# A change to a kernel

A Trainium2 kernel in Tile for eight cores. Each change is traced through the code before it is run; then its result is given, and at the end why.

## The inputs

From the reference program:

~~~python
kernel_name = 'mk_conv_attn_hybrid_d2_conv_nchw256_8f0463'
~~~

The reference program's inputs, by name, type and shape, before any split over the cores:

~~~text
x: bfloat16 [8, 256, 32, 32]
L0_conv_q_w: bfloat16 [256, 256]
L0_conv_kv_w: bfloat16 [512, 256]
L0_conv_proj_w: bfloat16 [256, 256]
L0_conv_proj_b: bfloat16 [256]
L0_conv_norm_w: bfloat16 [256]
L0_conv_norm_b: bfloat16 [256]
L0_conv_global_tokens: bfloat16 [256]
L0_conv_ln1_w: bfloat16 [1]
L0_conv_ln1_b: bfloat16 [1]
L0_conv_gqk_w: bfloat16 [512, 256]
L0_conv_gqk_b: bfloat16 [512]
L0_conv_dconv_w: bfloat16 [4, 256, 1, 3, 3]
L0_conv_dconv_b: bfloat16 [4, 256]
L1_attn_Wq: bfloat16 [256, 256]
L1_attn_bq: bfloat16 [256]
L1_attn_Wk: bfloat16 [256, 256]
L1_attn_bk: bfloat16 [256]
L1_attn_Wv: bfloat16 [256, 256]
L1_attn_bv: bfloat16 [256]
L1_ffn_Wr: bfloat16 [256, 8]
L1_ffn_br: bfloat16 [8]
L1_ffn_W1: bfloat16 [8, 256, 256]
L1_ffn_b1: bfloat16 [8, 256]
L1_ffn_g1: bfloat16 [8, 256]
L1_ffn_be1: bfloat16 [8, 256]
L1_ffn_m1: bfloat16 [8, 256]
L1_ffn_v1: bfloat16 [8, 256]
L1_ffn_W2: bfloat16 [8, 256, 256]
L1_ffn_b2: bfloat16 [8, 256]
L1_ffn_g2: bfloat16 [8, 256]
L1_ffn_be2: bfloat16 [8, 256]
L1_ffn_m2: bfloat16 [8, 256]
L1_ffn_v2: bfloat16 [8, 256]
L1_ffn_Wo: bfloat16 [8, 256, 256]
L1_ffn_bo: bfloat16 [8, 256]
~~~

## The kernel

This version passes the check below. Parts that the changes do not touch are left out, as marked.

~~~python
from contextlib import ExitStack
import concourse.tile as tile
import concourse.bass as bass
from concourse import mybir
F = mybir.dt.float32
B = mybir.dt.bfloat16
ACT = mybir.ActivationFunctionType
ALU = mybir.AluOpType
AX = mybir.AxisListType
ET = mybir.EngineType
NK = 1426
NKP = 1440
LOFF = [0, 1024, 1280, 1401]
LDIM = [32, 16, 11, 5]
POFF = [0, 1156, 1480, 1649]
PTOT = 1698
def input_shard_spec():
    return {"x": (("core_a", "core_b", "hbm"), None, None, None)}
def kernel(tc, ins, outs):
    nc = tc.nc
    V, S, G, T = nc.vector, nc.scalar, nc.gpsimd, nc.tensor
    SC0 = 32 ** -0.5
    SC1 = 256 ** -0.5
    LIM = 36.0
    PRI = 600
    with tc.sbuf_pool(name="sb", bufs=1) as sb, tc.sbuf_pool(name="wk", bufs=3) as wk, ExitStack() as ctx, ExitStack() as ctx_ps, tc.tile_pool(name="dr", bufs=1, space=bass.MemoryType.DRAM) as dr:
        at_ctx = tc.sbuf_pool(name="at", bufs=1)
        at = at_ctx.__enter__()
        tmp_ctx = tc.sbuf_pool(name="tmp", bufs=1)
        tmp = tmp_ctx.__enter__()
        def mk(shape, dt, name):
            return sb.tile(shape, dt, name=name)
        def ma(shape, dt, name):
            return at.tile(shape, dt, name=name)
        def mt(shape, dt, name):
            return tmp.tile(shape, dt, name=name)
        def load(eng, shape, src, name, mk=mk):
            t = mk(shape, B, name)
            eng.dma_start(out=t[:], in_=src)
            return t
        def loadt(eng, shape, src, name):
            return load(eng, shape, src, name, mt)
        x = ma([128, 2, 1024], B, "x")
        xin = ins["x"][0].rearrange("(a p) h w -> a p (h w)", p=128)
        ln1b = load(nc.gpsimd, [128, 1], ins["L0_conv_ln1_b"].rearrange("(a c) -> a c", a=1).to_broadcast([128, 1]), "ln1b")
        nc.sync.dma_start(out=x[:, 0, :], in_=xin[0])
        nc.scalar.dma_start(out=x[:, 1, :], in_=xin[1])
        kvw = loadt(nc.sync, [128, 4, 256], ins["L0_conv_kv_w"].rearrange("(a p) c -> p a c", p=128), "kvw")
        qw = loadt(nc.scalar, [128, 2, 256], ins["L0_conv_q_w"].rearrange("(a p) c -> p a c", p=128), "qw")
        dwv = mk([128, 2, 36], B, "dwv")
        for a in range(2):
            (nc.sync, nc.scalar)[a].dma_start(out=dwv[:, a, :].rearrange("p (l t) -> p l t", l=4),
                                in_=ins["L0_conv_dconv_w"].rearrange("l (a p) o kh kw -> a p l (o kh kw)", p=128)[a])
        dcr = load(nc.sync, [4, 256], ins["L0_conv_dconv_b"][:, :], "dcr")
        nw = load(nc.sync, [128, 2], ins["L0_conv_norm_w"].rearrange("(a p) -> p a", p=128), "nw")
        projw = loadt(nc.sync, [128, 2, 256], ins["L0_conv_proj_w"].rearrange("(a p) c -> p a c", p=128), "projw")
        wq = load(nc.sync, [128, 2, 256], ins["L1_attn_Wq"].rearrange("(a p) c -> p a c", p=128), "wq")
        wkk = load(nc.sync, [128, 2, 256], ins["L1_attn_Wk"].rearrange("(a p) c -> p a c", p=128), "wkk")
        wv = load(nc.sync, [128, 2, 256], ins["L1_attn_Wv"].rearrange("(a p) c -> p a c", p=128), "wv")
        nb = load(nc.sync, [128, 2], ins["L0_conv_norm_b"].rearrange("(a p) -> p a", p=128), "nb")
        projb = load(nc.sync, [1, 256], ins["L0_conv_proj_b"].rearrange("(a c) -> a c", a=1), "projb")
        bq = load(nc.sync, [128, 2], ins["L1_attn_bq"].rearrange("(a p) -> p a", p=128), "bq")
        bv = load(nc.sync, [1, 256], ins["L1_attn_bv"].rearrange("(a c) -> a c", a=1), "bv")
        br = load(nc.sync, [1, 8], ins["L1_ffn_br"].rearrange("(a c) -> a c", a=1), "br")
        gqkw = mt([128, 2, 2, 256], B, "gqkw")
        gqkb = mk([128, 2, 2], B, "gqkb")
        for a in range(2):
            for hh in range(4):
                r0 = (a * 4 + hh) * 64
                nc.sync.dma_start(out=gqkw[32 * hh:32 * hh + 32, a, :, :],
                                  in_=ins["L0_conv_gqk_w"][r0:r0 + 64, :].rearrange("(t j) c -> j t c", t=2))
                nc.sync.dma_start(out=gqkb[32 * hh:32 * hh + 32, a, :],
                                  in_=ins["L0_conv_gqk_b"][r0:r0 + 64].rearrange("(t j) -> j t", t=2))
        prm = mt([8, 10, 256], B, "prm")
        for i, k in enumerate(["b1", "g1", "be1", "m1", "v1", "b2", "g2", "be2", "m2", "v2"]):
            nc.sync.dma_start(out=prm[:, i, :], in_=ins["L1_ffn_" + k][:, :])
        wr = load(nc.sync, [128, 2, 8], ins["L1_ffn_Wr"].rearrange("(a p) e -> p a e", p=128), "wr")
        bo = load(nc.sync, [8, 256], ins["L1_ffn_bo"][:, :], "bo")
        w1 = load(nc.sync, [128, 8, 2, 256], ins["L1_ffn_W1"].rearrange("e (a p) h -> p e a h", p=128), "w1")
        w2 = load(nc.sync, [128, 8, 2, 256], ins["L1_ffn_W2"].rearrange("e (a p) h -> p e a h", p=128), "w2")
        wo = load(nc.sync, [128, 8, 2, 256], ins["L1_ffn_Wo"].rearrange("e (a p) h -> p e a h", p=128), "wo")
        eps5 = mk([128, 1], F, "eps5")
        V.memset(eps5[:], 1e-5)
        eps3 = mk([128, 1], F, "eps3")
        V.memset(eps3[:], 1e-3)
        gm = mk([128, 16, 8], F, "gm")
        G.memset(gm[:], 0.125)
        G.affine_select(out=gm[:], in_=gm[:], compare_op=ALU.is_ge, fill=0.0, base=0,
                        pattern=[[-8, 16], [0, 8]], channel_multiplier=1)
        G.affine_select(out=gm[:], in_=gm[:], compare_op=ALU.is_ge, fill=0.0, base=7,
                        pattern=[[8, 16], [0, 8]], channel_multiplier=-1)
        ident = mk([128, 128], B, "ident")
        identf = mk([128, 128], F, "identf")
        for t in (ident, identf):
            V.memset(t[:], 0.0)
            G.affine_select(out=t[:], in_=t[:], compare_op=ALU.not_equal, fill=1.0, base=0,
                            pattern=[[-1, 128]], channel_multiplier=1)
        i32 = mk([128, 32], B, "i32")
        for g in range(4):
            V.tensor_copy(i32[32 * g:32 * g + 32, :], ident[32 * g:32 * g + 32, 32 * g:32 * g + 32])
        kp = mt([128, 4, PTOT], B, "kp")
        for l in range(4):
            d = LDIM[l]
            w = d + 2
            v = kp[:, :, POFF[l]:POFF[l] + w * w]
            rows = v.rearrange("p m (y x) -> p m y x", x=w)
            G.memset(rows[:, :, 0:w:w - 1, :], 0.0)
            G.memset(v[:, :, w - 1:w - 1 + w * (d + 1)].rearrange("p m (y x) -> p m y x", x=w)[:, :, :, 0:2], 0.0)
        pk = mk([128, 4, 256], B, "pk")
        V.memset(pk[:], -1.0 / 256)
        for c in range(4):
            G.affine_select(out=pk[32 * c:32 * c + 32], in_=pk[32 * c:32 * c + 32], compare_op=ALU.not_equal,
                            fill=1.0 - 1.0 / 256, base=-(c % 2) * 128, pattern=[[-32, 4], [1, 256]],
                            channel_multiplier=-1)
        ones32 = mk([128, 32], B, "ones32")
# ... lines 116 to 118 left out
        X = mt([128, 4, NKP], B, "X")
# ... lines 120 to 135 left out
        gl = mk([128, 1], F, "gl")
        with tc.manual_schedule(engines={ET.Activation}):
            S.activation(gl[:], ln1b[:], ACT.Gelu)
            tbl = S.preload_act_table_set("natural_log_exp_and_others")
        def after_tbl(i):
            tc.add_manual_dep(i.ins, tbl.ins.name, mybir.DependencyInfo(
                mybir.DependencyClass.NoSync, mybir.DependencyReason.DATA), reason="act table")
            return i
        def rsqrt(out, in_, eps, tmp):
            after_tbl(S.activation(tmp, in_, ACT.Ln, bias=eps))
            S.activation(out, tmp, ACT.Exp, scale=-0.5)
        xn = mt([128, 2, 1024], B, "xn")
        qT = ma([128, 2, 1024], B, "qT")
        khat = ma([128, 2, NKP], B, "khat")
        vhat = ma([128, 11, 256], B, "vhat")
        att = ma([128, 2, 1024], B, "att")
        msb = mk([128, 2, 256], B, "msb")
        xb = ma([128, 8, 256], F, "xb")
        wvT = mk([128, 2, 256], B, "wvT")
        amat = mk([128, 2, 256], B, "amat")
        qb = mk([128, 2], F, "qb")
        bvb = mk([128, 256], F, "bvb")
        brb = mk([128, 8], F, "brb")
        c1 = mk([128, 2, 2, 8], F, "c1")
        with tc.psum_pool(name="pa", bufs=6, reuse_waits="tile") as pa, \
                tc.psum_pool(name="pm", bufs=2, reuse_waits="tile") as pm_:
            def ps(dt=F):
                return pa.tile([128, 512], dt, name="mm")
            def pq(dt=F):
                return pm_.tile([128, 512], dt, name="mi")
            ei = [0]
            def evac(out, in_):
                ei[0] += 1
                if ei[0] % 5 in (0, 2):
                    V.tensor_copy(out, in_)
                else:
                    S.copy(out, in_)
            st = mk([128, 2, 2, 6], F, "st")
            mv = mk([128, 2, 2], F, "mv")
            for a in range(2):
                for i in range(2):
                    V.bn_stats(st[:, a, i, :], x[:, a, 512 * i:512 * i + 512])
                V.bn_aggr(mv[:, a, :], st[:, a].rearrange("p i s -> p (i s)"))
            ex = mk([128, 2, 2], F, "ex")
            V.tensor_copy(ex[:, 0, :], mv[:, :, 0])
            V.tensor_tensor(ex[:, 1, :], mv[:, :, 0], mv[:, :, 0], ALU.mult)
            V.tensor_tensor(ex[:, 1, :], ex[:, 1, :], mv[:, :, 1], ALU.add)
            gp = ps()
            T.matmul(gp[:, 0:4], gm[:].rearrange("p a b -> p (a b)"), ex[:].rearrange("p a b -> p (a b)"),
                     start=True, stop=True)
            gs = mk([128, 4], F, "gs")
            V.tensor_copy(gs[:], gp[:, 0:4])
            gv = mk([128, 2], F, "gv")
            V.tensor_tensor(gv[:], gs[:, 0:2], gs[:, 0:2], ALU.mult)
            V.tensor_tensor(gv[:], gs[:, 2:4], gv[:], ALU.subtract)
            grs = mk([128, 2], F, "grs")
            rsqrt(grs[:], gv[:], eps5[:], gv[:])
            gnm = mk([128, 2], F, "gnm")
            V.scalar_tensor_tensor(gnm[:], gs[:, 0:2], -1.0, grs[:], ALU.mult, ALU.mult)
            for a in range(2):
                xn_last = V.tensor_scalar(xn[:, a, :], x[:, a, :], grs[:, a:a + 1], gnm[:, a:a + 1], ALU.mult, ALU.add)
            behind_xn = ExitStack()
            behind_xn.enter_context(tc.issue_after(xn_last.ins))
            pjT = mt([128, 2, 256], B, "pjT")
            pjp = mt([128, 2, 8, 32], B, "pjp")
            xt = mt([128, 8, 256], B, "xt")
            def misc_xt():
                for t in range(4):
                    p = pq(B)
                    for k in range(4):
                        T.transpose(p[:, 128 * k:128 * k + 128], x[:, k % 2, 256 * t + 128 * (k // 2):256 * t + 128 * (k // 2) + 128], ident[:])
                    S.copy(xt[:, 2 * t:2 * t + 2, :].rearrange("p t c -> p (t c)"), p[:])
            misc_xt()
            kvwT = mt([128, 2, 512], B, "kvwT")
            qwT = mt([128, 2, 256], B, "qwT")
            for kc in range(2):
                p = ps(B)
                for m in range(4):
                    T.transpose(p[:, 128 * m:128 * m + 128], kvw[:, m, 128 * kc:128 * kc + 128], ident[:])
                S.copy(kvwT[:, kc, :], p[:])
            for kc in range(2):
                p = ps(B)
                for m in range(2):
                    T.transpose(p[:, 128 * m:128 * m + 128], qw[:, m, 128 * kc:128 * kc + 128], ident[:])
                S.copy(qwT[:, kc, :].rearrange("p (h d) -> p d h", h=8),
                       p[:, 0:256].rearrange("p (d h) -> p d h", h=8))
            dv4 = dwv[:].rearrange("p a (l t) -> p a l t", l=4)
            V.tensor_scalar(dv4[:, :, :, 4:5], dv4[:, :, :, 4:5], 1.0, None, ALU.add)
            dg = mt([128, 72, 32], B, "dg")
            for l in range(4):
                for a in range(2):
                    o = a * 36 + l * 9
                    V.tensor_tensor(dg[:, o:o + 9, :], i32[:].unsqueeze(1).to_broadcast([128, 9, 32]),
                                    dwv[:, a, 9 * l:9 * l + 9].unsqueeze(2).to_broadcast([128, 9, 32]), ALU.mult)
            p = pq()
            for c in range(4):
                for g in range(4):
                    o = (c % 2) * 128 + g * 32
                    T.matmul(p[32 * c:32 * c + 32, 4 * g:4 * g + 4], dcr[0:4, o:o + 32], ident[0:4, 0:4],
                             start=True, stop=True, tile_position=(0, 32 * c), skip_group_check=True)
            dcbf = mk([128, 4, 4], F, "dcbf")
            V.tensor_copy(dcbf[:].rearrange("p g l -> p (g l)"), p[:, 0:16])
            nws = mk([128, 2], F, "nws")
            V.tensor_scalar(nws[:], nw[:], SC0, None, ALU.mult)
            behind_xn.close()
            xp = mt([128, 2, 402], B, "xp")
            xv = x[:].rearrange("p a (y x) -> p (a y) x", x=32)
            def add(o, a, b):
                G.tensor_tensor(o, a, b, ALU.add)
            def pool11(o, i, sl):
                mid, ends = sl(o, 1, 10, 1), sl(o, 0, 11, 10)
                add(mid, sl(i, 2, 27, 3), sl(i, 3, 28, 3))
                add(mid, mid, sl(i, 4, 29, 3))
                add(mid, mid, sl(i, 5, 30, 3))
                add(ends, sl(i, 0, 30, 29), sl(i, 1, 31, 29))
                add(ends, ends, sl(i, 2, 32, 29))
                G.tensor_scalar(ends, ends, 4.0 / 3, 0.0, ALU.mult, ALU.add)
            def pool5(o, i, h, sl):
                lo, mid, hi = sl(o, 0, 2, 1), sl(o, 2, 3, 1), sl(o, 3, 5, 1)
                add(lo, sl(h, 0, 4, 3), sl(h, 1, 5, 3))
                add(lo, lo, sl(h, 2, 6, 3))
                add(lo, lo, sl(i, 6, 13, 6))
                add(hi, sl(h, 10, 14, 3), sl(h, 11, 15, 3))
                add(hi, hi, sl(h, 12, 16, 3))
                add(hi, hi, sl(i, 19, 26, 6))
                add(mid, sl(h, 6, 7, 1), sl(h, 7, 8, 1))
                add(mid, mid, sl(h, 8, 9, 1))
                add(mid, mid, sl(h, 9, 10, 1))
                G.tensor_scalar(mid, mid, 7.0 / 8, 0.0, ALU.mult, ALU.add)
            def slx(t, a, b, s):
                return t[:, :, a:b:s]
            def sly(t, a, b, s):
                return t[:, :, a:b:s, :]
            h2s = mt([128, 64, 16], F, "h2s")
            o2 = mt([128, 2, 16, 16], F, "o2")
            h11 = mt([128, 64, 11], F, "h11")
            o11 = mt([128, 2, 11, 11], F, "o11")
            h5 = mt([128, 64, 5], F, "h5")
            h5p = mt([128, 2, 16, 5], F, "h5p")
            o5 = mt([128, 2, 5, 5], F, "o5")
            add(h2s[:], xv[:, :, 0:32:2], xv[:, :, 1:32:2])
            h2v = h2s[:].rearrange("p (a y) x -> p a y x", a=2)
# ... lines 278 to 284 left out
            grl = mk([128, 3, 2], F, "grl")
            for i, n in enumerate((4, 16, 49)):
                V.tensor_scalar(grl[:, i, :], grs[:], 1.0 / n, None, ALU.mult)
            for i, (t, off, d) in enumerate(((o2, 0, 16), (o11, 256, 11), (o5, 377, 5))):
                for a in range(2):
                    G.tensor_scalar(xp[:, a, off:off + d * d], t[:, a].rearrange("p i j -> p (i j)"),
                                    grl[:, i, a:a + 1], gnm[:, a:a + 1], ALU.mult, ALU.add)
            def padded(l, m):
                d = LDIM[l]
                return kp[:, m, POFF[l]:POFF[l] + (d + 2) * (d + 2)].rearrange("p (y x) -> p y x", x=d + 2)
            for n in range(2):
                for m in range(4):
                    p = ps()
                    for kc in range(2):
                        T.matmul(p[:], kvwT[:, kc, 128 * m:128 * m + 128], xn[:, kc, 512 * n:512 * n + 512],
                                 start=kc == 0, stop=kc == 1)
                    evac(padded(0, m)[:, 1 + 16 * n:17 + 16 * n, 1:33], p[:].rearrange("p (y x) -> p y x", x=32))
            for m in range(2):
                for n in range(2):
# ... lines 304 to 307 left out
                    if n:
                        V.tensor_scalar(qT[:, m, 512 * n:512 * n + 512], p[:], nws[:, m:m + 1], None, ALU.mult)
                    else:
                        S.activation(qT[:, m, 512 * n:512 * n + 512], p[:], ACT.Copy, scale=nws[:, m:m + 1])
            fg = [True]
            PS = [ps]
            def conv_taps(l, y0, ny, pg, t0, t1):
                d = LDIM[l]
                for tap in range(t0, t1):
                    dy, dx = tap // 3, tap % 3
                    for c in range(4):
                        for g in pg:
                            T.matmul(pg[g][32 * c:32 * c + 32, 0:ny * d],
                                     dg[32 * g:32 * g + 32, (c % 2) * 36 + l * 9 + tap, :],
                                     padded(l, c)[32 * g:32 * g + 32, y0 + dy:y0 + dy + ny, dx:dx + d],
                                     start=tap == 0, stop=tap == 8, tile_position=(32 * g, 32 * c))
                if t1 < 9:
                    return
                for g in pg:
                    o = LOFF[l] + y0 * d
                    if not fg[0] or g % 2:
                        V.tensor_scalar(X[:, g, o:o + ny * d], pg[g][:, 0:ny * d], dcbf[:, g, l:l + 1], None, ALU.add)
                    else:
                        S.activation(X[:, g, o:o + ny * d], pg[g][:, 0:ny * d], ACT.Identity, bias=dcbf[:, g, l:l + 1])
            def conv_items(l, y0, ny, gs_, step):
                pg = {}
                def piece(t0):
                    if t0 == 0:
                        for g in gs_:
                            pg[g] = PS[0]()
                    conv_taps(l, y0, ny, pg, t0, t0 + step)
                return [lambda t0=t0: piece(t0) for t0 in range(0, 9, step)]
            def conv(l, y0, ny):
                for f in conv_items(l, y0, ny, range(4), 9):
                    f()
            kc_ = mt([128, 2, NKP], B, "kc_")
            sq = mt([128, 2, NKP], B, "sq")
            rk = mt([128, NKP], B, "rk")
            lnk = mt([128, 512], F, "lnk")
            vst = mk([128, 12, 6], F, "vst")
            vmv = mk([128, 12, 2], F, "vmv")
            vraw = mt([128, 12, 256], B, "vraw")
            xl = mt([128, 4, 4, 32], B, "xl")
            vrs = mk([128, 12], F, "vrs")
            vln = mk([128, 12], F, "vln")
            def kv_k(n0, n1, ms=(0, 1)):
                w = n1 - n0
                for m in ms:
                    p = PS[0]()
                    for g in range(4):
                        T.matmul(p[:, 0:w], pk[0:64, g, 128 * m:128 * m + 128], X[0:64, g, n0:n1],
                                 start=g == 0, stop=g == 3)
                    if fg[0] and m:
                        S.copy(kc_[:, m, n0:n1], p[:, 0:w])
                    else:
                        V.tensor_copy(kc_[:, m, n0:n1], p[:, 0:w])
                    eng = V if fg[0] else G
                    eng.tensor_tensor(sq[:, m, n0:n1], kc_[:, m, n0:n1], kc_[:, m, n0:n1], ALU.mult)
            def kv_v(j):
                p = PS[0]()
                for g in range(4):
                    if j < 11:
                        lhs = X[64:128, g, 128 * j:128 * j + 128]
                    else:
                        lhs = xl[64:128, g].rearrange("p r k -> p (r k)")
                    T.matmul(p[:, 0:256], lhs, pk[64:128, g, :], start=g == 0, stop=g == 3)
                if fg[0]:
                    S.copy(vraw[:, j, :], p[:, 0:256])
                else:
                    V.tensor_copy(vraw[:, j, :], p[:, 0:256])
                V.bn_stats(vst[:, j, :], vraw[:, j, :])
                V.bn_aggr(vmv[:, j, :], vst[:, j, :])
            def kv_r(n0, n1):
                w = n1 - n0
                p = PS[0]()
                for m in range(2):
                    T.matmul(p[:, 0:w], avg[:], sq[:, m, n0:n1], start=m == 0, stop=m == 1)
                rsqrt(rk[:, n0:n1], p[:, 0:w], eps5[:], lnk[:, 0:w])
                for m in range(2):
                    V.tensor_tensor(khat[:, m, n0:n1], kc_[:, m, n0:n1], rk[:, n0:n1], ALU.mult)
            after_v = [None]
            def kv_vr(j0, j1):
                rsqrt(vrs[:, j0:j1], vmv[:, j0:j1, 1], eps5[:], vln[:, j0:j1])
                for j in range(j0, min(j1, 11)):
                    after_v[0] = G.tensor_scalar(vhat[:, j, :], vraw[:, j, :], vrs[:, j:j + 1], 0.0, ALU.mult, ALU.add)
            def misc_pj():
                for a in range(2):
                    G.tensor_copy(pjp[:, a], projw[:, a, :].rearrange("p (w h) -> p h w", h=8))
                for kc in range(2):
                    p = pq(B)
                    for m in range(2):
                        T.transpose(p[:, 128 * m:128 * m + 128],
                                    pjp[:, m, 4 * kc:4 * kc + 4, :].rearrange("p h w -> p (h w)"), ident[:])
                        T.transpose(p[:, 256 + 128 * m:384 + 128 * m], wv[:, m, 128 * kc:128 * kc + 128], ident[:])
                    S.copy(pjT[:, kc, :], p[:, 0:256])
                    S.copy(wvT[:, kc, :], p[:, 256:512])
            def misc_am():
                for m in range(2):
                    p = pq()
                    for a in range(2):
                        T.matmul(p[:, 0:256], wq[:, a, 128 * m:128 * m + 128], wkk[:, a, :], start=a == 0, stop=a == 1)
                    S.copy(amat[:, m, :], p[:, 0:256])
                    p = pq()
                    for a in range(2):
                        T.matmul(p[:, 0:1], wkk[:, a, 128 * m:128 * m + 128], bq[:, a:a + 1], start=a == 0, stop=a == 1)
                    V.tensor_copy(qb[:, m:m + 1], p[:, 0:1])
                p = pq()
                T.matmul(p[:, 0:256], onesrow[:], bv[:], start=True, stop=True)
                S.copy(bvb[:], p[:, 0:256])
                p = pq()
                T.matmul(p[:, 0:8], onesrow[:], br[:], start=True, stop=True)
                V.tensor_copy(brb[:], p[:, 0:8])
            misc_pj()
            misc_am()
            def kv_pooled(m):
                p = PS[0]()
                for kc in range(2):
                    T.matmul(p[:, 0:402], kvwT[:, kc, 128 * m:128 * m + 128], xp[:, kc, :], start=kc == 0, stop=kc == 1)
                for l in range(1, 4):
                    d = LDIM[l]
                    o = LOFF[l] - 1024
                    S.copy(padded(l, m)[:, 1:d + 1, 1:d + 1], p[:, o:o + d * d].rearrange("p (y x) -> p y x", x=d))
            conv(0, 0, 16)
            kv_k(0, 512)
            for j in range(4):
                kv_v(j)
            kv_r(0, 512)
            kv_vr(0, 4)
            qmx = mk([128, 1], F, "qmx")
            V.tensor_reduce(qmx[:], qT[:].rearrange("p m n -> p (m n)"), AX.X, ALU.max, apply_absolute_value=True)
            p = pq()
            T.transpose(p[0:1, 0:128], qmx[:], identf[:])
            qm1 = mk([1, 1], F, "qm1")
            V.tensor_reduce(qm1[:], p[0:1, 0:128], AX.X, ALU.max)
            qok = mk([1, 1], F, "qok")
            V.tensor_scalar(qok[:], qm1[:], LIM / (16.0 * 32 ** 0.5), None, ALU.is_le)
            p = pq()
            T.matmul(p[:, 0:1], onesrowf[:], qok[:], start=True, stop=True)
            qokb = mk([128, 1], F, "qokb")
            V.tensor_copy(qokb[:], p[:, 0:1])
            hm = mk([128, 4], F, "hm")
            V.tensor_scalar(hm[:], bm[:, 0:128:32], qokb[:], None, ALU.mult)
            qM = ma([128, 2, 4, 1024], B, "qM")
            for m in range(2):
                for h in range(4):
                    (V, G)[m].tensor_scalar(qM[:, m, h, :], qT[:, m, :], hm[:, h:h + 1], 0.0, ALU.mult, ALU.add)
            for m in range(4):
                kv_pooled(m)
            conv(0, 16, 16)
            s8 = [mk([8, 256], F, "s8%d" % L) for L in range(2)]
            for L in range(2):
                rsqrt(s8[L][:], prm[:, 5 * L + 4, :], eps3[0:8, :], s8[L][:])
        pS = ctx_ps.enter_context(tc.psum_pool(name="pS", bufs=2, reuse_waits="tile"))
        pN = ctx_ps.enter_context(tc.psum_pool(name="pN", bufs=1, reuse_waits="tile"))
        pb = ctx_ps.enter_context(tc.psum_pool(name="pb", bufs=2, reuse_waits="tile"))
        def pq(dt=F):
            return pb.tile([128, 512], dt, name="bg")
        fg[0] = False
        PS[0] = pq
        pk0 = [mt([128, 512], F, "kvw"), mt([128, 512], F, "kvwT")]
        pk1, pk2 = mt([128, 2, 512], F, "h2s"), mt([128, 2, 512], F, "xn")
        part = [[pk0[0][:], pk0[1][:]], [pk1[:, 0, :], pk1[:, 1, :]], [pk2[:, 0, :], pk2[:, 1, :]]]
        def scores0(qh, quad, j, i):
            q0 = 512 * qh
            if j == 11:
                if i:
                    return []
                s = pS.tile([128, 2, 512], F, name="S")
                T.matmul(s[:, 0, :], kbd[:, quad, :], qT[:, quad, q0:q0 + 512], start=True, stop=True)
                return [s]
            s = pS.tile([128, 2, 512], F, name="S")
            for h in (2 * i, 2 * i + 1):
                T.matmul(s[:, h % 2, :], khat[:, quad, 128 * j:128 * j + 128], qM[:, quad, h, q0:q0 + 512],
                         start=True, stop=True)
            return [s]
        def attention(blocks):
            steps = [(qh, quad, j, j0, j1) for qh, quad, j0, j1 in blocks for j in range(j0, j1)]
            nsp = scores0(*steps[0][:3], 0) + scores0(*steps[0][:3], 1)
            for i, (qh, quad, j, j0, j1) in enumerate(steps):
                sp = nsp
                pp = [wk.tile([128, 2, 512], B, name="P", bufs=6) for _ in sp]
# ... lines 489 to 497 left out
                if j == j0:
                    num = pN.tile([128, 512], F, name="num")
                    den = pN.tile([128, 512], F, name="den")
# ... lines 501 to 519 left out
                rd = wk.tile([128, 512], F, name="rd", bufs=1)
                ns = wk.tile([128, 512], F, name="ns", bufs=1)
# ... lines 522 to 535 left out
        att_gen = attention([(0, 0, 0, 8), (0, 1, 0, 8), (1, 0, 0, 8), (0, 0, 8, 12), (0, 1, 8, 12), (1, 0, 8, 12), (1, 1, 0, 12)])
        def run(n, items):
            done = 0
            for k in range(1, n + 1):
                todo = 0
                while done + todo < len(items) and done + todo < len(items) * k / n:
                    todo += 1
                next(att_gen, None)
                for f in items[done:done + todo]:
                    if f:
                        f()
                done += todo
        def chain(g, n):
            return [lambda: next(g, None)] * n
        def do(f, *a):
            return lambda: f(*a)
        def last_keys_x():
            for g in range(4):
                V.tensor_copy(xl[64:128, g], X[64:128, g, 1408:1440].unsqueeze(1).to_broadcast([64, 4, 32]))
        def last_keys():
            for quad in range(2):
                for h in range(4):
                    V.tensor_scalar(kbd[32 * h:32 * h + 32, quad, 32 * h:32 * h + 32],
                                    khat[32 * h:32 * h + 32, quad, 1408:1440], qokb[32 * h:32 * h + 32, :], None, ALU.mult)
                    G.tensor_scalar(vbd[32 * h:32 * h + 32, quad, 32 * h:32 * h + 32],
                                    vraw[32 * h:32 * h + 32, 11, quad * 128 + 32 * h:quad * 128 + 32 * h + 32],
                                    vrs[32 * h:32 * h + 32, 11:12], 0.0, ALU.mult, ALU.add)
        sd = [None, None]
        def misc_bn():
            cc8 = [mt([8, 256], F, "cc8%d" % L) for L in range(2)]
            for L in range(2):
                pb_, pgm, pbe, pm, pv = [prm[:, 5 * L + i, :] for i in range(5)]
                G.tensor_tensor(s8[L][:], s8[L][:], pgm, ALU.mult)
                G.tensor_tensor(cc8[L][:], pb_, pm, ALU.subtract)
                G.tensor_tensor(cc8[L][:], cc8[L][:], s8[L][:], ALU.mult)
                G.tensor_tensor(cc8[L][:], cc8[L][:], pbe, ALU.add)
            yield
            yield
            for L in range(2):
                p = pq()
                for a in range(2):
                    T.transpose(p[:, 8 * a:8 * a + 8], cc8[L][:, 128 * a:128 * a + 128], identf[0:8, 0:8])
                V.tensor_copy(c1[:, L].rearrange("p a e -> p (a e)"), p[:, 0:16])
            yield
        def fold_bn(L, eh):
            w = (w1, w2)[L]
            if eh == 0:
                sd[L] = dr.tile([8, 256], F, name="sd%d" % L)
                nc.sync.dma_start(out=sd[L][:], in_=s8[L][:])
            sbc = mk([128, 4, 256], F, "sbc")
            nc.sync.dma_start(out=sbc[:], in_=sd[L][4 * eh:4 * eh + 4, :].unsqueeze(0).to_broadcast([128, 4, 256]))
            with tc.issue_after(after_v[0].ins):
                for a in range(2):
                    G.tensor_tensor(w[:, 4 * eh:4 * eh + 4, a, :], w[:, 4 * eh:4 * eh + 4, a, :], sbc[:], ALU.mult)
        manual = tc.manual_schedule(engines={ET.PE})
        manual.__enter__()
        run(3, [do(kv_k, 512, 1024, (0,)), do(kv_k, 512, 1024, (1,)), do(kv_v, 4), do(kv_v, 5), do(kv_r, 512, 1024),
                do(kv_v, 6), do(kv_v, 7), do(kv_vr, 4, 8)])
        items = []
        for (l, ny) in ((1, 16), (2, 11), (3, 5)):
            for gg in ((0, 1), (2, 3)):
                items += conv_items(l, 0, ny, gg, 3)
        items += [last_keys_x, do(kv_k, 1024, 1440, (0,)), do(kv_k, 1024, 1440, (1,)), do(kv_v, 8), do(kv_v, 9),
                  do(kv_r, 1024, 1440), do(kv_v, 10), do(kv_v, 11), do(kv_vr, 8, 12), last_keys]
        bn = chain(misc_bn(), 3) + [do(fold_bn, L, eh) for L in range(2) for eh in range(2)]
        for i, f in enumerate(bn):
            items.insert(2 + 3 * i, f)
        run(20, items)
        rsum = mk([128, 2, 2], F, "rsum")
        wqk = mk([128, 2, 2], F, "wqk")
        nbb = mk([128, 2, 128], B, "nbb")
        biasb = mk([128, 256], F, "biasb")
        nwf = mk([128, 2], F, "nwf")
        msw = mk([128, 2, 256], B, "msw")
        def misc_wat():
            V.tensor_reduce(rsum[:], gqkw[:], AX.X, ALU.add)
            V.scalar_tensor_tensor(wqk[:], rsum[:], gl[:], gqkb[:], ALU.mult, ALU.add)
            dk = [mk([128, 32], F, "dk%d" % a) for a in range(2)]
            for a in range(2):
                V.tensor_scalar(dk[a][:], i32[:], wqk[:, a, 1:2], None, ALU.mult)
            V.tensor_copy(nbb[:], nb[:].unsqueeze(2).to_broadcast([128, 2, 128]))
            V.tensor_copy(nwf[:], nw[:])
            yield
            wbd, wbT = [], []
            for a in range(2):
                p = pq()
                T.matmul(p[:, 0:32], bm[:], dk[a][:], start=True, stop=True)
                dots = mk([128, 32], F, "dots%d" % a)
                V.tensor_scalar(dots[:], p[:, 0:32], wqk[:, a, 0:1], SC0, ALU.mult, ALU.mult)
                nmx = mk([128, 1], F, "nmx%d" % a)
                V.tensor_reduce(nmx[:], dots[:], AX.X, ALU.max, negate=True)
                wa = mk([128, 32], F, "wa%d" % a)
                wsum = mk([128, 1], F, "wsum%d" % a)
                S.activation(wa[:], dots[:], ACT.Exp, bias=nmx[:])
                V.tensor_reduce(wsum[:], wa[:], AX.X, ALU.add)
                V.reciprocal(wsum[:], wsum[:])
                wbd.append(mk([128, 4, 32], B, "wbd%d" % a))
                V.scalar_tensor_tensor(wbd[a][:], bm[:].rearrange("p (h w) -> p h w", h=4), wsum[:],
                                       wa[:].unsqueeze(1).to_broadcast([128, 4, 32]), ALU.mult, ALU.mult)
            yield
            yield
            for a in range(2):
                p = pq(B)
                T.transpose(p[:, 0:128], wbd[a][:].rearrange("p h w -> p (h w)"), ident[:])
                wbT.append(mk([128, 128], B, "wbT%d" % a))
                V.tensor_copy(wbT[a][:], p[:, 0:128])
            yield
            for a in range(2):
                p = pq()
                T.matmul(p[:, 0:256], wbT[a][:], pjT[:, a, :], start=True, stop=True)
                V.tensor_copy(msb[:, a, :], p[:, 0:256])
                V.tensor_scalar(msw[:, a, :], msb[:, a, :], nwf[:, a:a + 1], None, ALU.mult)
            yield
            p = pq()
            for a in range(2):
                T.matmul(p[:, 0:256], nbb[:, a, :], msb[:, a, :], start=a == 0, stop=False)
            T.matmul(p[:, 0:256], onesrow[:], projb[:], start=False, stop=True)
            V.tensor_copy(biasb[:], p[:, 0:256])
            yield
        def misc_xb():
            for t in range(8):
                G.tensor_tensor(xb[:, t, :], xt[:, t, :], biasb[:], ALU.add)
        run(12, chain(misc_wat(), 7) + [misc_xb])
        tmp_ctx.__exit__(None, None, None)
        late = ctx.enter_context(tc.sbuf_pool(name="late", bufs=1, side="right", reuse_waits="tile"))
        def ml(shape, dt, name):
            return late.tile(shape, dt, name=name)
        l1_ctx = ExitStack()
        t2b = ml([128, 8, 256], B, "t2b")
        uT = ml([128, 2, 1024], B, "uT")
        lg = ml([128, 64], F, "lg")
        lga = ml([128, 8, 64], F, "lga")
        l1 = l1_ctx.enter_context(tc.sbuf_pool(name="l1", bufs=1, reuse_waits="tile"))
        def m1(shape, dt, name):
            return l1.tile(shape, dt, name=name)
        x1 = m1([128, 8, 256], F, "x1")
        x1b = m1([128, 8, 256], F, "x1b")
        that = m1([128, 8, 256], B, "that")
# ... lines 674 to 678 left out
        PT = m1([128, 8, 1024], B, "PT")
# ... lines 680 to 687 left out
        def proj(h, i):
            t = 4 * h + 2 * i
            p = pq()
            for k in range(2):
                for a in range(2):
# ... lines 693 to 700 left out
        def norm(src, h, quick):
            hs = slice(4 * h, 4 * h + 4)
            rsqrt(rs8[:, hs], mv8[:, hs, 1], eps5[:], ln8[:, hs])
            V.scalar_tensor_tensor(nm8[:, hs], mv8[:, hs, 0], -1.0, rs8[:, hs], ALU.mult, ALU.mult)
            for k in range(4):
                t = 4 * h + k
                if k % 2 == 0:
                    V.tensor_scalar(that[:, t, :], src[:, t, :], mv8[:, t, 0:1], rs8[:, t:t + 1], ALU.subtract, ALU.mult)
                elif quick:
                    S.activation(that[:, t, :], src[:, t, :], ACT.Identity, scale=rs8[:, t:t + 1], bias=nm8[:, t:t + 1])
                else:
                    G.tensor_scalar(that[:, t, :], src[:, t, :], rs8[:, t:t + 1], nm8[:, t:t + 1], ALU.mult, ALU.add)
        def transp(dst, h, quick):
            for a in range(2):
                p = pq(B)
                for k in range(4):
                    T.transpose(p[:, 128 * k:128 * k + 128], that[:, 4 * h + k, 128 * a:128 * a + 128], ident[:])
                if quick and a:
                    S.copy(dst[:, a, 512 * h:512 * h + 512], p[:])
                else:
                    V.tensor_copy(dst[:, a, 512 * h:512 * h + 512], p[:])
        def queries(h, quick, ms=(0, 1)):
            hs = slice(512 * h, 512 * h + 512)
            for m in ms:
                p = pq()
                for a in range(2):
                    T.matmul(p[:], amat[:, a, 128 * m:128 * m + 128], tT[:, a, hs], start=a == 0, stop=a == 1)
                if quick and m:
                    S.activation(qpT[:, m, hs], p[:], ACT.Identity, bias=qb[:, m:m + 1])
                else:
                    V.tensor_scalar(qpT[:, m, hs], p[:], qb[:, m:m + 1], None, ALU.add)
                (V if quick else G).tensor_tensor(sq1[:, m, :], qpT[:, m, hs], qpT[:, m, hs], ALU.mult)
        def query_bound(h):
            p = pq()
            for m in range(2):
                T.matmul(p[:], avg[:], sq1[:, m, :], start=m == 0, stop=m == 1)
            V.tensor_reduce(qn1[:, h:h + 1], p[:], AX.X, ALU.max)
            V.tensor_scalar(scl[:, h:h + 1], qn1[:, h:h + 1], LIM * LIM / 256.0, SC1, ALU.is_le, ALU.mult)
        def values(h, i, quick):
            t = 4 * h + 2 * i
            p = pq()
            for k in range(2):
                for a in range(2):
                    T.matmul(p[:, 256 * k:256 * k + 256], tT[:, a, 128 * (t + k):128 * (t + k) + 128], wvT[:, a, :],
                             start=a == 0, stop=a == 1)
            o, i_ = vaug[:, t:t + 2, 0:256], p[:].rearrange("p (t c) -> p t c", t=2)
            if quick and i:
                S.copy(o, i_)
            else:
                V.tensor_copy(o, i_)
        def scores(tp, n):
            s = pS.tile([128, 2, 512], F, name="S")
            for i in range(2):
                t = 2 * tp + i
                for a in range(2):
                    T.matmul(s[:, i, :], tT[:, a, 128 * t:128 * t + 128], qpT[:, a, 512 * n:512 * n + 512],
                             start=a == 0, stop=a == 1)
            S.activation(PT[:, 2 * tp:2 * tp + 2, 512 * n:512 * n + 512], s[:], ACT.Exp, scale=scl[:, n:n + 1])
        def pv(t):
            p = pN.tile([128, 512], F, name=("num", "den")[t % 2])
            for k in range(8):
                T.matmul(p[:, 0:257], PT[:, k, 128 * t:128 * t + 128], vaug[:, k, :], start=k == 0, stop=k == 7)
            rd = wk.tile([128, 1], F, name="rd1", bufs=3)
            V.reciprocal(rd[:], p[:, 256:257])
            V.scalar_tensor_tensor(t2[:, t, :], p[:, 0:256], rd[:], x1b[:, t, :], ALU.mult, ALU.add)
            V.bn_stats(st8[:, t, :], t2[:, t, :])
            V.bn_aggr(mv8[:, t, :], st8[:, t, :])
            G.tensor_scalar(t2b[:, t, :], t2[:, t, :], 1.0, 0.0, ALU.mult, ALU.add)
        def logits(h):
            p = pq()
            for k in range(4):
                t = 4 * h + k
                for a in range(2):
                    T.matmul(p[:, 8 * k:8 * k + 8], uT[:, a, 128 * t:128 * t + 128], wr[:, a, :], start=a == 0, stop=a == 1)
            V.tensor_copy(lg[:, 32 * h:32 * h + 32], p[:, 0:32])
        items = [None, do(proj, 0, 0), do(proj, 0, 1), do(norm, x1, 0, False), None, None, None, do(transp, tT, 0, False),
                 None, do(queries, 0, False, (0,)), do(queries, 0, False, (1,)), do(values, 0, 0, False),
                 do(values, 0, 1, False), do(query_bound, 0)]
# ... lines 779 to 812 left out
        ctx_ps.close()
        ffn = ctx.enter_context(tc.sbuf_pool(name="ffn", bufs=1, reuse_waits="tile"))
        def m2(shape, dt, name):
            return ffn.tile(shape, dt, name=name)
# ... lines 817 to 820 left out
        with tc.psum_pool(name="pF", bufs=8, reuse_waits="tile") as pF:
            def psf(dt=F):
                return pF.tile([128, 512], dt, name="mm")
            def layers12(n):
                n0 = 512 * n
                for e in range(8):
                    hb = ffn.tile([128, 2, 512], B, name="h1", bufs=3)
# ... lines 828 to 858 left out
            wd = dr.tile([8, 1024], B, name="wd")
# ... lines 860 to 897 left out
~~~

## The check

Each version is built for the chip and then run in the instruction-level simulator with its race detector on. The run must end, and the outputs must be finite and agree with the reference within bounds. A version can fail by a data race, a semaphore race, a deadlock, NaN or inf, wrong values, a read of memory that it has not written, or a refusal by the build. The simulator fills memory that was never written with NaN and refuses most reads of bytes that still belong to an earlier tile. Tile gives a tile its slot at its first write; tiles of one tag take their slots in the order in which the code first writes them, while other ready work may be reordered; a deadlock over slots is found when the kernel is built. The race detector takes semaphore waits and drains, with what follows from them, as order. Queue order serves between TensorE's matmuls and transposes, except in the row-tile case below; on another engine it does not order a compute instruction's write after an earlier compute instruction's read, whatever the distance. It also counts as data races, when nothing orders them, two engines on one PSUM bank and 32-partition quadrant, reads included; two matmuls from different row tiles of one tiling mode into one bank and quadrant; and two Pool instructions in which different Q7 cores both read or both write the same 16 partitions, the cores being counted from each operand's start partition. A wait on an engine's compute instruction covers its earlier compute instructions. Most reads of SBUF or PSUM bytes last written under another tensor's name are refused, padding included.

## Change 1, to the kernel above

~~~diff
--- before.py
+++ after.py
@@ -96,8 +96,6 @@
             G.affine_select(out=t[:], in_=t[:], compare_op=ALU.not_equal, fill=1.0, base=0,
                             pattern=[[-1, 128]], channel_multiplier=1)
         i32 = mk([128, 32], B, "i32")
-        for g in range(4):
-            V.tensor_copy(i32[32 * g:32 * g + 32, :], ident[32 * g:32 * g + 32, 32 * g:32 * g + 32])
         kp = mt([128, 4, PTOT], B, "kp")
         for l in range(4):
             d = LDIM[l]
@@ -163,6 +161,8 @@
                 return pa.tile([128, 512], dt, name="mm")
             def pq(dt=F):
                 return pm_.tile([128, 512], dt, name="mi")
+            order = tc.manual_schedule(engines={ET.PE})
+            order.__enter__()
             ei = [0]
             def evac(out, in_):
                 ei[0] += 1
@@ -170,6 +170,16 @@
                     V.tensor_copy(out, in_)
                 else:
                     S.copy(out, in_)
+            pjT = mt([128, 2, 256], B, "pjT")
+            pjp = mt([128, 2, 8, 32], B, "pjp")
+            xt = mt([128, 8, 256], B, "xt")
+            def misc_xt(ts):
+                for t in ts:
+                    p = pq(B)
+                    for k in range(4):
+                        T.transpose(p[:, 128 * k:128 * k + 128], x[:, k % 2, 256 * t + 128 * (k // 2):256 * t + 128 * (k // 2) + 128], ident[:])
+                    S.copy(xt[:, 2 * t:2 * t + 2, :].rearrange("p t c -> p (t c)"), p[:])
+            misc_xt((0, 1))
             st = mk([128, 2, 2, 6], F, "st")
             mv = mk([128, 2, 2], F, "mv")
             for a in range(2):
@@ -196,16 +206,7 @@
                 xn_last = V.tensor_scalar(xn[:, a, :], x[:, a, :], grs[:, a:a + 1], gnm[:, a:a + 1], ALU.mult, ALU.add)
             behind_xn = ExitStack()
             behind_xn.enter_context(tc.issue_after(xn_last.ins))
-            pjT = mt([128, 2, 256], B, "pjT")
-            pjp = mt([128, 2, 8, 32], B, "pjp")
-            xt = mt([128, 8, 256], B, "xt")
-            def misc_xt():
-                for t in range(4):
-                    p = pq(B)
-                    for k in range(4):
-                        T.transpose(p[:, 128 * k:128 * k + 128], x[:, k % 2, 256 * t + 128 * (k // 2):256 * t + 128 * (k // 2) + 128], ident[:])
-                    S.copy(xt[:, 2 * t:2 * t + 2, :].rearrange("p t c -> p (t c)"), p[:])
-            misc_xt()
+            misc_xt((2, 3))
             kvwT = mt([128, 2, 512], B, "kvwT")
             qwT = mt([128, 2, 256], B, "qwT")
             for kc in range(2):
@@ -221,6 +222,8 @@
                        p[:, 0:256].rearrange("p (d h) -> p d h", h=8))
             dv4 = dwv[:].rearrange("p a (l t) -> p a l t", l=4)
             V.tensor_scalar(dv4[:, :, :, 4:5], dv4[:, :, :, 4:5], 1.0, None, ALU.add)
+            for g in range(4):
+                V.tensor_copy(i32[32 * g:32 * g + 32, :], ident[32 * g:32 * g + 32, 32 * g:32 * g + 32])
             dg = mt([128, 72, 32], B, "dg")
             for l in range(4):
                 for a in range(2):
@@ -377,6 +380,7 @@
                     V.tensor_copy(vraw[:, j, :], p[:, 0:256])
                 V.bn_stats(vst[:, j, :], vraw[:, j, :])
                 V.bn_aggr(vmv[:, j, :], vst[:, j, :])
+            khat_last = [None]
             def kv_r(n0, n1):
                 w = n1 - n0
                 p = PS[0]()
@@ -384,7 +388,7 @@
                     T.matmul(p[:, 0:w], avg[:], sq[:, m, n0:n1], start=m == 0, stop=m == 1)
                 rsqrt(rk[:, n0:n1], p[:, 0:w], eps5[:], lnk[:, 0:w])
                 for m in range(2):
-                    V.tensor_tensor(khat[:, m, n0:n1], kc_[:, m, n0:n1], rk[:, n0:n1], ALU.mult)
+                    khat_last[0] = V.tensor_tensor(khat[:, m, n0:n1], kc_[:, m, n0:n1], rk[:, n0:n1], ALU.mult)
             after_v = [None]
             def kv_vr(j0, j1):
                 rsqrt(vrs[:, j0:j1], vmv[:, j0:j1, 1], eps5[:], vln[:, j0:j1])
@@ -392,7 +396,7 @@
                     after_v[0] = G.tensor_scalar(vhat[:, j, :], vraw[:, j, :], vrs[:, j:j + 1], 0.0, ALU.mult, ALU.add)
             def misc_pj():
                 for a in range(2):
-                    G.tensor_copy(pjp[:, a], projw[:, a, :].rearrange("p (w h) -> p h w", h=8))
+                    V.tensor_copy(pjp[:, a], projw[:, a, :].rearrange("p (w h) -> p h w", h=8))
                 for kc in range(2):
                     p = pq(B)
                     for m in range(2):
@@ -417,8 +421,6 @@
                 p = pq()
                 T.matmul(p[:, 0:8], onesrow[:], br[:], start=True, stop=True)
                 V.tensor_copy(brb[:], p[:, 0:8])
-            misc_pj()
-            misc_am()
             def kv_pooled(m):
                 p = PS[0]()
                 for kc in range(2):
@@ -426,13 +428,12 @@
                 for l in range(1, 4):
                     d = LDIM[l]
                     o = LOFF[l] - 1024
-                    S.copy(padded(l, m)[:, 1:d + 1, 1:d + 1], p[:, o:o + d * d].rearrange("p (y x) -> p y x", x=d))
+                    V.tensor_copy(padded(l, m)[:, 1:d + 1, 1:d + 1], p[:, o:o + d * d].rearrange("p (y x) -> p y x", x=d))
             conv(0, 0, 16)
+            misc_pj()
             kv_k(0, 512)
             for j in range(4):
                 kv_v(j)
-            kv_r(0, 512)
-            kv_vr(0, 4)
             qmx = mk([128, 1], F, "qmx")
             V.tensor_reduce(qmx[:], qT[:].rearrange("p m n -> p (m n)"), AX.X, ALU.max, apply_absolute_value=True)
             p = pq()
@@ -441,6 +442,10 @@
             V.tensor_reduce(qm1[:], p[0:1, 0:128], AX.X, ALU.max)
             qok = mk([1, 1], F, "qok")
             V.tensor_scalar(qok[:], qm1[:], LIM / (16.0 * 32 ** 0.5), None, ALU.is_le)
+            rest = conv_items(0, 16, 16, range(4), 3)
+            rest[0]()
+            kv_r(0, 512)
+            kv_vr(0, 4)
             p = pq()
             T.matmul(p[:, 0:1], onesrowf[:], qok[:], start=True, stop=True)
             qokb = mk([128, 1], F, "qokb")
@@ -451,12 +456,16 @@
             for m in range(2):
                 for h in range(4):
                     (V, G)[m].tensor_scalar(qM[:, m, h, :], qT[:, m, :], hm[:, h:h + 1], 0.0, ALU.mult, ALU.add)
-            for m in range(4):
-                kv_pooled(m)
-            conv(0, 16, 16)
+            rest[1]()
+            rest[2]()
+            misc_am()
+            behind_k = ExitStack()
+            behind_k.enter_context(tc.issue_after(khat_last[0].ins))
             s8 = [mk([8, 256], F, "s8%d" % L) for L in range(2)]
             for L in range(2):
                 rsqrt(s8[L][:], prm[:, 5 * L + 4, :], eps3[0:8, :], s8[L][:])
+            behind_k.close()
+            order.__exit__(None, None, None)
         pS = ctx_ps.enter_context(tc.psum_pool(name="pS", bufs=2, reuse_waits="tile"))
         pN = ctx_ps.enter_context(tc.psum_pool(name="pN", bufs=1, reuse_waits="tile"))
         pb = ctx_ps.enter_context(tc.psum_pool(name="pb", bufs=2, reuse_waits="tile"))
@@ -591,15 +600,17 @@
         manual.__enter__()
         run(3, [do(kv_k, 512, 1024, (0,)), do(kv_k, 512, 1024, (1,)), do(kv_v, 4), do(kv_v, 5), do(kv_r, 512, 1024),
                 do(kv_v, 6), do(kv_v, 7), do(kv_vr, 4, 8)])
-        items = []
+        bn = chain(misc_bn(), 3)
+        folds = [do(fold_bn, L, eh) for L in range(2) for eh in range(2)]
+        items = bn[:1] + [do(kv_pooled, m) for m in range(4)] + bn[1:]
         for (l, ny) in ((1, 16), (2, 11), (3, 5)):
             for gg in ((0, 1), (2, 3)):
                 items += conv_items(l, 0, ny, gg, 3)
+            if folds:
+                items += [folds.pop(0)]
         items += [last_keys_x, do(kv_k, 1024, 1440, (0,)), do(kv_k, 1024, 1440, (1,)), do(kv_v, 8), do(kv_v, 9),
                   do(kv_r, 1024, 1440), do(kv_v, 10), do(kv_v, 11), do(kv_vr, 8, 12), last_keys]
-        bn = chain(misc_bn(), 3) + [do(fold_bn, L, eh) for L in range(2) for eh in range(2)]
-        for i, f in enumerate(bn):
-            items.insert(2 + 3 * i, f)
+        items += folds
         run(20, items)
         rsum = mk([128, 2, 2], F, "rsum")
         wqk = mk([128, 2, 2], F, "wqk")
@@ -608,6 +619,8 @@
         nwf = mk([128, 2], F, "nwf")
         msw = mk([128, 2, 256], B, "msw")
         def misc_wat():
+            behind_k = ExitStack()
+            behind_k.enter_context(tc.issue_after(khat_last[0].ins))
             V.tensor_reduce(rsum[:], gqkw[:], AX.X, ALU.add)
             V.scalar_tensor_tensor(wqk[:], rsum[:], gl[:], gqkb[:], ALU.mult, ALU.add)
             dk = [mk([128, 32], F, "dk%d" % a) for a in range(2)]
@@ -615,6 +628,7 @@
                 V.tensor_scalar(dk[a][:], i32[:], wqk[:, a, 1:2], None, ALU.mult)
             V.tensor_copy(nbb[:], nb[:].unsqueeze(2).to_broadcast([128, 2, 128]))
             V.tensor_copy(nwf[:], nw[:])
+            behind_k.close()
             yield
             wbd, wbT = [], []
             for a in range(2):
~~~

### Trace

1. Hunks in order.
- i32: the four V copies from `ident` leave the setup and reappear before `dg`.
- PE: `order = tc.manual_schedule(engines={ET.PE})` opens after the pools `pa` (6 banks, tag mm) and `pm` (2 banks, tag mi), and closes before they do.
- `misc_xt` takes a list: t = 0, 1 before the statistics, t = 2, 3 after `xn`; `pjT`, `pjp` and `xt` are declared earlier.
- `khat_last` records the V product in `kv_r`.
- The `pjp` copy goes from G to V; `misc_pj` and `misc_am` move later.
- The pooled evacuation goes from S to V.
- The second conv half becomes three pieces of 3 taps, with `kv_r(0, 512)`, `kv_vr(0, 4)` and the `qok` work between them.
- `kv_pooled(0..3)` moves into `run(20)`, so it draws from `pb` (2 banks, tag bg).
- The `s8` rsqrt and the head of `misc_wat` get `issue_after`.
- The order of `bn` and the folds inside `items` changes.

2. i32. Printed readers are `dg` and, later, `dk`. The new copies stand directly above `dg` and fill [32g:32g+32] for g = 0..3, all 128 partitions. Lines 116 to 118 and 120 to 135 are left out and could read it; nothing printed does. Both operands start in the same quadrant, and each copy has one input.

3. misc_xt. Transposes read `x` (DMA-loaded) and `ident` (written in setup). Trip t=0 writes mi slot 0 and S copies xt[:,0:2]; t=1 takes slot 1 and xt[:,2:4]; t=2 needs slot 0 back, which needs only the S copy; t=3 fills xt[:,6:8]. The union is all 8. Each bf16 transpose writes 128 columns, an even aligned run, and no accumulation shares the bank.

4. Can in-order PE lock against the slots? After xt(0,1) comes the `gp` matmul, needing `gm` and the V statistics, which do not depend on PE. Then xt(2,3), the `kvwT` and `qwT` transposes and the `dcr` matmuls follow, each waiting for its slot at most on an evacuation of an earlier tile. In the key part, `conv(0, 0, 16)` takes 4 mm tiles and releases them through V and S. `misc_pj` takes two mi tiles, each evacuated by two S copies. `kv_k` and `kv_v` use mm one at a time. No evacuation there needs a later PE instruction.

5. Split conv. `rest[0]()` allocates four mm tiles and runs taps 0..2, `start` at tap 0. These 4 of 6 banks stay open. `kv_r(0, 512)` takes a fifth; `qok` uses mi. `rest[1]` runs taps 3..5; `rest[2]` runs 6..8 with `stop=tap == 8` and then evacuates. At most 5 mm banks are held at once. Could another `start` clear the open groups' bits? The Trainium skill's PSUM page confines that clear to one bank and its written quadrants, and every intervening matmul lies in another tile, hence another bank. Inside the conv, row tile g writes only `pg[g]`, so two row tiles never meet in one bank. The halves write X columns 0..511 and 512..1023; `kv_k(0, 512)` and `kv_v(0..3)` read only the first.

6. Moved small reads. `kv_r` needs `sq` and `kc_` columns 0..511 from `kv_k(0, 512)`, still ahead. `kv_vr(0, 4)` needs `vmv` 0..3, also ahead. The `pjp` copy reads `projw` in SBUF, legal on V. `misc_pj` writes `pjT` and `wvT`, while `misc_wat` reads `pjT` only in `run(12)`. `misc_am` fills `amat`, `qb`, `bvb` and `brb` in the first phase, before `queries`.

7. kv_pooled reads the old `kvwT`, yet the code has already called `mt([128, 512], F, "kvwT")` for `pk0[1]`. Does the new tile take the bytes first? A slot goes to a tile at its first write, so the question is when `part[0]` is written. That code is partly left out in attention; the blocks say the first partial sum exists only after keys j = 0..7, eight steps. `run(3)` makes 3 `next` calls. Items in `run(20)`: 3 bn + 4 pooled + 18 conv + 10 last + 4 folds = 39. k=1: bound 1.95, items 0, 1 (bn, pooled 0). k=2: bound 3.9, items 2, 3. k=3: bound 5.85, items 4, 5 (pooled 3, bn). So the last pooled matmul is traced after call 6, ahead of the eighth step. The later writer waits for old accessors; nothing in pooled depends on `part`. Closed by the item position, assuming one yield per step as `run` uses it.

8. Other operands of pooled. `xp` keeps its own tag and is filled by G in the first phase. The tags h2s and xn are reused by `part[1]` and `part[2]`, but pooled reads neither. Output is columns 0..401 fp32, one bank. V copies 256, 121 and 25 values into the interiors of levels 1 to 3; G has zeroed the borders. Level sums 256+121+25 = 402 agree. One PSUM input on V is legal.

9. Items order. Convs l=1..3 follow all four pooled items. Each group holds both `pb` banks through three pieces; any `pq()` inside would block PE. bn items now lie before the convs, and folds sit after whole levels and use no PSUM. The third bn call, which transposes `cc8`, precedes conv. Pooled 3 lies directly before bn[1], and both `pb` banks free through V. No hold-and-wait cycle appears.

10. Folds. pop(0) three times gives (0,0), (0,1), (1,0); `items += folds` adds (1,1). `sd[L]` is made at eh=0 before eh=1. bn[:1] multiplies `s8` before any fold's DMA. `after_v[0]` is always an earlier G instruction. `kv_vr(8, 12)` and `last_keys` finish at k=20, after 23 calls; the 24th step is the first that can prefetch j=8 of block (0,0,8,12), as i=24. In time.

11. issue_after. The `s8` block traces only S instructions while `khat_last` is on V, so no edge results. In `misc_wat` the V instructions queue behind an earlier `khat` product, and the context closes before `yield`. Edges point backwards in the trace, so by themselves they form no cycle. The after_tbl edges are unchanged.

12. Forecast. No fault follows from the printed lines. The riskiest new access is pooled's read of the old `kvwT` beside its successor of the same tag; it closes because `bn[:1] + [do(kv_pooled, m) ...]` is traced by call 6, before the eighth step can produce a partial sum. The residual doubt is the left-out setup lines that might read `i32`, and the left-out attention. A pass is expected.

Verdict before the run: it passes the check (chance of passing: 82 in 100).

### Result

The version passed the check.

## Why change 1 passed

A near version deadlocked:

~~~text
concourse.bass_interp.DeadlockException: Deadlock detected!
Tile bg_1229 (needed by I-1230, InstMatmult from kernel.py::586) is waiting for a slot of tag 'bg' (without tag= or offset=, a tile's tag is its name) of pool 'pb' (bufs=2); all of that tag's slots are held by bg_1161, bg_1162.
If the tiles on a line above must be live at the same time, raise bufs= for their tag or give some of them another tag.
Core 0, ins I-1231, InstMatmult from kernel.py::586 deadlocked waiting for instruction I-1230, InstMatmult from kernel.py::586 to start in instruction I-1231
[cut]
~~~

From that version to this one:

~~~diff
--- before.py
+++ after.py
@@ -601,13 +601,15 @@
         run(3, [do(kv_k, 512, 1024, (0,)), do(kv_k, 512, 1024, (1,)), do(kv_v, 4), do(kv_v, 5), do(kv_r, 512, 1024),
                 do(kv_v, 6), do(kv_v, 7), do(kv_vr, 4, 8)])
-        items = [do(kv_pooled, m) for m in range(4)]
+        bn = chain(misc_bn(), 3)
+        folds = [do(fold_bn, L, eh) for L in range(2) for eh in range(2)]
+        items = bn[:1] + [do(kv_pooled, m) for m in range(4)] + bn[1:]
         for (l, ny) in ((1, 16), (2, 11), (3, 5)):
             for gg in ((0, 1), (2, 3)):
                 items += conv_items(l, 0, ny, gg, 3)
+            if folds:
+                items += [folds.pop(0)]
         items += [last_keys_x, do(kv_k, 1024, 1440, (0,)), do(kv_k, 1024, 1440, (1,)), do(kv_v, 8), do(kv_v, 9),
                   do(kv_r, 1024, 1440), do(kv_v, 10), do(kv_v, 11), do(kv_vr, 8, 12), last_keys]
-        bn = chain(misc_bn(), 3) + [do(fold_bn, L, eh) for L in range(2) for eh in range(2)]
-        for i, f in enumerate(bn):
-            items.insert(2 + 3 * i, f)
+        items += folds
         run(20, items)
         rsum = mk([128, 2, 2], F, "rsum")
~~~

The easiest place to break is the supply of two `bg` banks in `pb` under in-order PE. `conv_items(l, 0, ny, gg, 3)` takes a bank for each of two g and keeps both through three pieces; only the last piece evacuates. The third `misc_bn` call also takes a `pq()` bank. In this version `items = bn[:1] + [do(kv_pooled, m) for m in range(4)] + bn[1:]` puts all three `bn` calls before the first conv piece, three of the folds each follow a whole level and the fourth ends the list, and no fold uses PSUM.

The near version started with four pooled items and used `items.insert(2 + 3 * i, f)`. The third call landed at index 8, between the second and third pieces of the first group (indices 7 and 9). Both banks were open there. Its transpose asked for a third and, by `manual_schedule` on PE, stood ahead of the piece that would free them. The message fits: `bg_1229` waits while `bg_1161` and `bg_1162` hold all slots. Counted back from the hunk header, line 586 is the `T.transpose` in `misc_bn`, so `bg_1229` is its tile; by the item order the two holders are the conv pair. In the kernel before the change the same insertion, without pooled items, put the call after the sixth piece, a group boundary. The rule, slots freed only by later work in a fixed PE order, comes from the code and the message.

On a chip. No chip run of this version is shown, and a pass in the simulator leaves that open.

The trace in hindsight. The forecast was right. Step 9 decides it: "Each group holds both `pb` banks through three pieces; any `pq()` inside would block PE". Its counts hold: two tiles per group, bn calls at items 0, 5 and 6, first conv piece at item 7. Step 5 is false in "At most 5 mm banks are held at once": four conv tiles and `kv_r`'s make five, but a `kv_v` tile not yet evacuated can occupy the sixth; with two such tiles `kv_r` would wait for one of them, without a cycle. Step 10 is false in "finish at k=20, after 23 calls": `kv_vr(8, 12)` and `last_keys` are items 36 and 37, and the bound at k=19 is 37.05, so both are traced at k=19, after 22 calls; only the last fold is left for k=20, and "In time" still holds. Step 7 and the end of step 10 assumed one yield per attention step, which is left out; step 2 left open the omitted setup readers of `i32`. The pass settles both doubts for the check. Step 12 ranked `kvwT` above the bank pair that the near run shows to be fragile.

To carry over. When items are added to a list into which other work is inserted by fixed index, recompute where each insertion lands: under in-order PE, a tile request between pieces of a group that holds all slots of its tag deadlocks.
